# A change to a kernel

A Trainium2 kernel in Tile for eight cores. Each change is traced through the code before it is run; then its result is given, and at the end why.

## The inputs

From the reference program:

~~~python
kernel_name = 'mk_seq_postln_d2_jaxref_r8_7d7fcf'
~~~

The reference program's inputs, by name, type and shape, before any split over the cores:

~~~text
L0_attn_x: bfloat16 [8, 256, 128]
L0_attn_Wq: bfloat16 [128, 128]
L0_attn_bq: bfloat16 [128]
L0_attn_Wk: bfloat16 [128, 128]
L0_attn_bk: bfloat16 [128]
L0_attn_Wv: bfloat16 [128, 128]
L0_attn_bv: bfloat16 [128]
L0_attn_Wo: bfloat16 [128, 128]
L0_attn_bo: bfloat16 [128]
L0_ffn_Ws: bfloat16 [128, 8]
L0_ffn_bs: bfloat16 [8]
L0_ffn_W1: bfloat16 [8, 128, 512]
L0_ffn_b1: bfloat16 [8, 512]
L0_ffn_W2: bfloat16 [8, 512, 128]
L0_ffn_b2: bfloat16 [8, 128]
L1_attn_Wq: bfloat16 [128, 128]
L1_attn_bq: bfloat16 [128]
L1_attn_Wl: bfloat16 [128, 32]
L1_attn_bl: bfloat16 [32]
L1_attn_Wk: bfloat16 [32, 128]
L1_attn_bk: bfloat16 [128]
L1_attn_Wv: bfloat16 [32, 128]
L1_attn_bv: bfloat16 [128]
L1_attn_Wo: bfloat16 [128, 128]
L1_attn_bo: bfloat16 [128]
L1_ffn_keys: bfloat16 [16, 128]
L1_ffn_w1: bfloat16 [16, 512, 128]
L1_ffn_b1: bfloat16 [16, 512]
L1_ffn_w2: bfloat16 [16, 128, 512]
L1_ffn_b2: bfloat16 [16, 128]
L1_ffn_rw: bfloat16 [16, 128]
L1_ffn_rb: bfloat16 [16]
~~~

## The kernel

This version passes the check below. Parts that the changes do not touch are left out, as marked.

~~~python
import contextlib
import numpy as np
import ml_dtypes
import concourse.bass as bass
from concourse import mybir
from concourse.masks import make_identity
F32 = mybir.dt.float32
BF = mybir.dt.bfloat16
F16 = mybir.dt.float16
I32 = mybir.dt.int32
AF = mybir.ActivationFunctionType
OP = mybir.AluOpType
AX = mybir.AxisListType
ET = mybir.EngineType
NH, HD, D, T2, P = 16, 8, 128, 2, 128
E0, E1, F = 8, 16, 512
NITER, NC_ = 4, 32
SC = float(1.0 / np.sqrt(8.0))
ALL8 = [list(range(8))]
def input_shard_spec():
    ax = ("core_a", "core_b", "hbm")
    return {
        "L0_attn_x": (ax, None, None),
        "L1_ffn_w1": (ax, None, None),
        "L1_ffn_w2": (ax, None, None),
        "L1_ffn_b1": (ax, None),
    }
def _tables():
    ident = np.eye(P, dtype=np.float32)
    pos = np.arange(256, dtype=np.float32).reshape(P, T2)
# ... lines 31 to 33 left out
    cosT = np.tile(np.cos(emb).transpose(2, 1, 0), (NH, 1, 1)).reshape(P, 256)
    sinT = np.tile(np.sin(emb).transpose(2, 1, 0), (NH, 1, 1)).reshape(P, 256)
    ct = np.concatenate([cosT, sinT], 1).astype(np.float32)
    pp = np.arange(P)
# ... lines 38 to 41 left out
    sp = np.zeros((P, 2, 4, P), np.float32)
    for h in range(NH):
        gg, j = h // 4, h % 4
# ... lines 45 to 52 left out
def kernel(tc, ins, outs):
# ... lines 54 to 62 left out
    EXPLN = "natural_log_exp_and_others"
    st = contextlib.ExitStack()
    with st:
        cp = st.enter_context(tc.sbuf_pool(name="const", bufs=1))
        wk = st.enter_context(tc.sbuf_pool(name="work", bufs=1))
        st.enter_context(tc.manual_schedule(engines={ET.PE, ET.Activation, ET.DVE, ET.Pool}))
        s.preload_act_table_set(EXPLN)
        xt = cp.tile([P, T2, D], BF, name="xt")
        wn = cp.tile([P, 4, D], BF, name="wn")
        cb = cp.tile([P, 128], BF, name="cb")
        cs = cp.tile([P, 8, 128], BF, name="cs")
        ct = cp.tile([P, 2, 256], F32, name="ct")
        cf = cp.tile([P, cf_np.shape[1]], F32, name="cf")
        brow = cp.tile([1, 5, D], BF, name="brow")
        W1 = cp.tile([P, E0, F], BF, name="W1")
        W1b = cp.tile([P, E0, F], BF, name="W1b")
        W2 = cp.tile([P, E0, 4, D], BF, name="W2")
        chh = cp.tile([P, NC_], F16, name="chh")
        ws0 = cp.tile([P, 2, E0], BF, name="ws0")
        b20 = cp.tile([E0, D], BF, name="b20")
        w1n = cp.tile([P, 2, 4, D], BF, name="w1n")
        w2n = cp.tile([P, 2, F], BF, name="w2n")
        b1T1 = cp.tile([P, 2, 4], BF, name="b1T1")
        wq1 = cp.tile([P, 2, D], BF, name="wq1")
        wl1 = cp.tile([P, 2, 32], BF, name="wl1")
        for t_ in (ws0, wq1, wl1):
            v.memset(t_[:, 1], 0.0)
        wkv = cp.tile([33, 2, D], BF, name="wkv")
        wo1 = cp.tile([P, D], BF, name="wo1")
        keys = cp.tile([E1, D], BF, name="keys")
        rw = cp.tile([E1, D], BF, name="rw")
        rb = cp.tile([E1, 1], BF, name="rb")
        b21 = cp.tile([E1, D], BF, name="b21")
# ... lines 96 to 105 left out
        def load_folded(t_, w, b):
            sy.dma_start(out=t_[0:127, 0], in_=ins[w][0:127, :])
            sy.dma_start(out=t_[0:127, 1], in_=ins[w][127:128, :].to_broadcast(t_[0:127, 1].shape))
            sy.dma_start(out=t_[127:128, 0], in_=ins[b][None, :])
        load_folded(ws0, "L0_ffn_Ws", "L0_ffn_bs")
        sy.dma_start(out=cf[:], in_=cfd[:, :])
        def load_W1(h):
            es = slice(h * 4, h * 4 + 4)
            sy.dma_start(out=W1[0:127, es], in_=ins["L0_ffn_W1"][es, 0:127].rearrange("e d f -> d e f"))
        def load_W1b(h):
            es = slice(h * 4, h * 4 + 4)
            sy.dma_start(
                out=W1b[0:127, es], in_=ins["L0_ffn_W1"][es, 127, :][None].to_broadcast([127, 4, F])
            )
# ... lines 120 to 140 left out
        idb = cb[:]
        frac = cf[:, 0:1]
        e8c = cf[:, 1:2]
        idf = cf[:, 2:130]
        wrm = cp.tile([P, 256], BF, name="wrm")
        v.memset(wrm[:], 0.0)
        ones_b = cp.tile([1, 256], BF, name="ones_b")
        v.memset(ones_b[:], 1.0)
        eps = cp.tile([P, 1], F32, name="eps")
        v.memset(eps[:], 1e-5)
        ones_c = cp.tile([P, 1], BF, name="ones_c")
        v.memset(ones_c[:], 1.0)
        wlT = cp.tile([33, P], BF, name="wlT")
        v.memset(wlT[32:33, :], 0.0)
        v.memset(wlT[32:33, 127:128], 1.0)
        vaug = cp.tile([P, T2, NH, 9], BF, name="vaug")
        v.memset(vaug[:, :, :, 8:9], 1.0)
        xa = []
        for i in range(3):
            t_ = cp.tile([P, T2, D], BF if i == 1 else F32, name=f"xa{i}")
            g.memset(t_[:, :, 127:128], 1.0)
            xa.append(t_)
        xr = [cp.tile([P, T2, D], F32, name=f"xr{i}") for i in range(3)]
        xc = cp.tile([P, T2, 1], F32, name="xc")
        def full_x(l):
            g.tensor_copy(xr[l][:, :, 0:127], xa[l][:, :, 0:127])
            g.tensor_copy(xr[l][:, :, 127:128], xc[:])
        wqp = cp.tile([P, NH, 32], BF, name="wqp")
        wkp = cp.tile([P, NH, 32], BF, name="wkp")
        g.memset(wqp[:], 0.0)
        g.memset(wkp[:], 0.0)
        def fold_w1(i):
            es = slice(i * 2, i * 2 + 2)
            g.tensor_tensor(W1[0:127, es], W1[0:127, es], W1b[0:127, es], OP.subtract)
        g.dma_start(out=b1T1[:], in_=ins["L1_ffn_b1"].rearrange("e (p c) -> p e c", c=4))
        def fold_w1n():
            a = w1n[:].rearrange("p e c d -> p (e c) d")
            g.tensor_tensor(
                a[:, :, 0:127], a[:, :, 0:127], a[:, :, 127:128].to_broadcast([P, 8, 127]), OP.subtract
            )
            g.tensor_copy(a[:, :, 127], b1T1[:].rearrange("p e c -> p (e c)"))
# ... lines 182 to 184 left out
        w12o = cp.tile([P, 2, 8, P], BF, name="w12o")
        w12 = cp.tile([P, E1, 8, P], BF, name="w12")
        ps = st.enter_context(tc.psum_pool(name="ps", bufs=1))
        def mt(shape, dt, name):
            return ps.tile(shape, dt, tag="m", name=name, bufs=3)
        def bg(shape, name, dt=F32):
            return ps.tile(shape, dt, tag="big", name=name, bufs=2)
        def sg(shape, dt, name):
            return ps.tile(shape, dt, tag="po", name=name, bufs=1)
        class Prep:
            def __init__(self, k):
                self.k, self.n = k, 0
            def half(self):
                if self.n == 0:
                    self.pt = mt([P, 2, 4, P], BF, "prep")
                e, k = self.n, self.k
                for c in range(4):
                    src = w1n[:, e, c, :] if k == 0 else w2n[:, e, :].rearrange("d (p c) -> d c p", c=4)[:, c, :]
                    pe.transpose(self.pt[:, e, c, :], src, idb)
                self.n += 1
                if self.n == 2:
                    v.tensor_copy(w12o[:, :, 4 * k : 4 * k + 4, :], self.pt[:])
        def warm(t_, n):
            for i in range(n):
                pe.matmul(t_[:, 0:256], wrm[:, 0:128], wrm[:], start=True, stop=True, skip_group_check=True)
        qkT = [cp.tile([P, 8, T2, P], BF, name=f"qkT{l}") for l in range(2)]
        PT = cp.tile([P, NH, T2, T2, P], BF, name="PT")
        chk = cp.tile([P, 2, 32], F32, name="chk")
        flag = [cp.tile([1, 1], I32, name=f"flag{l}") for l in range(2)]
        def scores(kq, qof, u):
            gg, pr = u // 2, u % 2
            pb = bg([P, 2, T2, 256], "pb")
            for kt in range(2):
                for jj in range(2):
                    j = pr * 2 + jj
                    r = slice(32 * j, 32 * j + 32)
                    pe.matmul(
                        pb[:, jj, kt, :],
                        kq[r, 4 + gg, kt, :],
                        qof(r, gg),
                        start=(kt == 0),
                        stop=(kt == 1),
                        skip_group_check=True,
                        tile_position=(32 * j, 0),
                    )
            return pb
        def probs_times_v(kq, va, qof, first, fill):
            po = sg([P, T2, NH, 16], F32, "po")
            pbs = list(first)
            for u in range(len(pbs), 2):
                pbs.append(scores(kq, qof, u))
            for u in range(8):
                h0 = u * 2
                s.activation(PT[:, h0 : h0 + 2], pbs[u][:], AF.Exp, scale=SC)
                if u < 6:
                    pbs.append(scores(kq, qof, u + 2))
                for h in (h0, h0 + 1):
                    for t in range(2):
                        for kt in range(2):
                            pe.matmul(
                                po[:, t, h, 0:9],
                                PT[:, h, kt, t, :],
                                va[:, kt, h, :],
                                start=(kt == 0),
                                stop=(kt == 1),
                                skip_group_check=True,
                            )
                if u in fill:
                    fill[u]()
            return po
        def residual(res, bo):
            pp = mt([P, T2, D], F32, "pp")
            ppf = pp[:].rearrange("p t d -> p (t d)")
            pe.matmul(ppf, res[0], res[1].rearrange("p t d -> p (t d)"), start=True, stop=False, skip_group_check=True)
            pe.matmul(
                pp[:], ones_b[:, 0:128], bo[:, None, :].to_broadcast([1, T2, D]),
                start=False, stop=False, skip_group_check=True,
            )
            return pp
        def attn_out(po, wo, pp, flag_t, mid=None, mid2=None):
            ri = wk.tile([P, T2, NH], F32, name="ri", tag="ri", bufs=1)
            v.reciprocal(ri[:], po[:, :, :, 8])
            oo = wk.tile([P, T2, D], BF, name="oo", tag="oo", bufs=1)
            v.tensor_mul(
                oo[:].rearrange("p t (h d) -> p (t h) d", d=8),
                po[:].rearrange("p t h c -> p (t h) c")[:, :, 0:8],
                ri[:].rearrange("p t h -> p (t h)")[:, :, None].to_broadcast([P, 32, 8]),
            )
            if mid is not None:
                mid()
            pt = mt([P, T2, P], BF, "pt")
            for t in range(2):
                pe.transpose(pt[:, t, :], oo[:, t, :], idb)
            oT = wk.tile([P, T2, P], BF, name="oT", tag="oT", bufs=1)
            v.tensor_copy(oT[:], pt[:])
            if flag_t is not None:
                ck = wk.tile([P, 2, 32], BF, name="ck", tag="ck", bufs=1)
                cs_ = wk.tile([P, 1], F32, name="cs_", tag="cs_", bufs=1)
                csb = wk.tile([P, 1], BF, name="csb", tag="csb", bufs=1)
                v.tensor_copy(chk[:, 0], po[:, :, :, 8])
                v.tensor_copy(chk[:, 1], ri[:])
                v.tensor_scalar(ck[:], chk[:], 1e-30, None, OP.is_ge, OP.add, accum_out=cs_[:])
                v.tensor_copy(csb[:], cs_[:])
            if mid2 is not None:
                mid2()
            for t in range(2):
                pe.matmul(pp[:, t, :], oT[:, t, :], wo, start=False, stop=True, skip_group_check=True)
            if flag_t is not None:
                pf = mt([1, 1], F32, "pf")
                pe.matmul(pf[:], csb[:], ones_c[:], start=True, stop=True)
                s.copy(flag_t[:], pf[:])
            return pp
        def layernorm(y, dst, w=D, full=None, mid=None):
            bst = wk.tile([P, T2, 6], F32, name="bst", tag="bst", bufs=1)
            mv = wk.tile([P, T2, 2], F32, name="mv", tag="mv", bufs=2)
            rs = wk.tile([P, T2], F32, name="rs", tag="rs", bufs=2)
            for t in range(2):
                v.bn_stats(bst[:, t], y[:, t, :])
            for t in range(2):
                v.bn_aggr(mv[:, t], bst[:, t])
            if mid is not None:
                mid()
            s.activation(rs[:], mv[:, :, 1], AF.Ln, bias=eps[:])
            s.activation(rs[:], rs[:], AF.Exp, scale=-0.5)
            def apply(o, n):
                for t in range(2):
                    v.tensor_scalar(
                        o[:, t, 0:n], y[:, t, 0:n], mv[:, t, 0:1], rs[:, t : t + 1], OP.subtract, OP.mult
                    )
            apply(dst, w)
            if full is not None and full.shape[-1] == 1:
                for t in range(2):
                    v.tensor_scalar(
                        full[:, t], y[:, t, 127:128], mv[:, t, 0:1], rs[:, t : t + 1], OP.subtract, OP.mult
                    )
            elif full is not None:
                return lambda: apply(full, D)
        def safe_attention(l, kq, va, wo, bo, res, dst, full):
            v.tensor_scalar(kq[:, 4:8], kq[:, 4:8], e8c, None, OP.add)
            kqv = kq[:].rearrange("p (w g) t i -> p w g (t i)", w=2)
            vav = va[:].rearrange("p t (g j) c -> p t g (j c)", g=4)
            mp = wk.tile([P, T2, 4, 32], BF, name="mp", tag="mp", bufs=1)
            v.memset(mp[:], 0.0)
            kst = wk.tile([P, 2, 256], BF, name="kst", tag="kst", bufs=1)
            vst = wk.tile([P, T2, 36], BF, name="vst", tag="vst", bufs=1)
            pst = wk.tile([P, 4, T2, 256], BF, name="pst", tag="pst", bufs=1)
            po = wk.tile([P, T2, NH, 9], F32, name="pos", tag="pos", bufs=1)
            pov = po[:].rearrange("p t (g j) c -> p t g (j c)", g=4)
            with tc.For_i(0, 4, hint_engines=()) as gg:
# ... lines 334 to 368 left out
                for j in range(4):
                    for t in range(2):
                        for kt in range(2):
                            pe.matmul(
# ... lines 373 to 376 left out
                                stop=(kt == 1),
                                skip_group_check=True,
                            )
                v.tensor_copy(
                    pov[:, :, one, :].rearrange("p t o i -> p t (o i)"), pg[:].rearrange("p t j c -> p t (j c)")
                )
            y = attn_out(po, wo, residual(res, bo), None)
            layernorm(y, dst, 127, full)
        def load_flag(l):
            return nc.values_load(
                flag[l][:],
                engines=[ET.PE, ET.Activation, ET.DVE, ET.Pool, ET.SP],
                min_val=0,
                max_val=8192,
                skip_runtime_bounds_check_because="a count of 8192 comparisons",
            )
        def fallback(l, bad, *a):
            with tc.If(bad >= 8192, preferred_fallthrough_block=False, label=f"fb{l}") as c:
                pass
            with c.Else():
                s.preload_act_table_set(EXPLN)
                safe_attention(l, *a)
                if l == 1:
                    s.preload_act_table(AF.Gelu)
        wsf = cp.tile([P, E0], F32, name="wsf")
        wvp = cp.tile([P, D], BF, name="wvp")
        wg1 = cp.tile([P, E1], F32, name="wg1")
        dmy = bg([P, 512], "dmy")
        warm(dmy, 14)
        px = mt([P, 5, P], BF, "px")
        pA = mt([P, 2, 256], F32, "pA")
        pv = mt([P, T2, D], F32, "pv")
        xT = wk.tile([P, T2, P], BF, name="xT")
        wT0 = wk.tile([P, 3, D], BF, name="wT0")
        woT0 = cp.tile([P, D], BF, name="woT0")
        for t in range(2):
            pe.transpose(px[:, t, :], xt[:, t, :], idb)
        v.tensor_copy(xT[:], px[:, 0:2, :])
        warm(dmy, 2)
        for i in range(2):
            pe.transpose(px[:, 2 + i, :], wn[:, i, :], idb)
        v.tensor_copy(wT0[:, 0:2], px[:, 2:4, :])
        for i in range(2):
            pe.matmul(pA[:, i, :], brow[:, i, :], ones_b[:], start=(i == 0), stop=False, skip_group_check=True)
        warm(dmy, 1)
        for i in range(2):
            pe.matmul(pA[:, i, :], wT0[:, i, :], xT[:], start=False, stop=True, skip_group_check=True)
        tcs = wk.tile([P, 2, 2, 256], BF, name="tcs")
        for i in range(2):
            for a in range(2):
                v.tensor_tensor(tcs[:, i, a], pA[:, i, :], ct[:, a, :], OP.mult)
        pe.transpose(px[:, 4, :], wn[:, 2, :], idb)
        s.copy(wT0[:, 2], px[:, 4, :])
        pe.matmul(
            pv[:], ones_b[:, 0:128], brow[:, 2:3, :].to_broadcast([1, T2, D]),
            start=True, stop=False, skip_group_check=True,
        )
        for t in range(2):
            pe.matmul(pv[:, t, :], xT[:, t, :], wT0[:, 2, :], start=False, stop=True, skip_group_check=True)
        kq = qkT[0]
        qof = lambda r, gg: kq[r, gg, :, :]
        kqv = kq[:].rearrange("p (w g) t i -> p g w (t i)", w=2)
        def spread(gg, eng):
            sp = mt([P, 2, 256], F32, "sp")
            for i in range(2):
                for a in range(2):
                    pe.matmul(
                        sp[:, i, :], cs[:, a * 4 + gg, :], tcs[:, i, a],
                        start=(a == 0), stop=(a == 1), skip_group_check=True,
                    )
            eng(kqv[:, gg], sp[:])
        dmy = bg([P, 512], "dmy")
        for i, eng in enumerate((s.copy, v.tensor_copy)):
            sp0 = mt([P, 256], F32, "sp0")
            for a in range(2):
                pe.matmul(
                    sp0[:], cs[:, a * 4, :], tcs[:, i, a], start=(a == 0), stop=(a == 1), skip_group_check=True
                )
                if i == 0:
# ... lines 456 to 458 left out
        first = [scores(kq, qof, u) for u in range(2)]
        v.tensor_copy(vaug[:, :, :, 0:8], pv[:].rearrange("p t (h d) -> p t h d", d=8))
        spread(1, v.tensor_copy)
        spread(2, v.tensor_copy)
        def fill_wo():
            pw = mt([P, P], BF, "pw")
            pe.transpose(pw[:], wn[:, 3, :], idb)
            v.tensor_copy(woT0[:], pw[:])
            v.tensor_tensor(wsf[:], ws0[:, 0], ws0[:, 1], OP.subtract)
            v.tensor_tensor(wlf[:], wl1[:, 0], wl1[:, 1], OP.subtract)
        wlf = wk.tile([P, 32], BF, name="wlf")
        def fold_l1a():
            pwl = mt([32, P], BF, "pwl")
            pe.transpose(pwl[:], wlf[:], idb)
            v.tensor_copy(wlT[0:32, :], pwl[:])
            q3 = lambda i: wq1[:, i].rearrange("p (h d) -> p h d", d=8)
            v.tensor_tensor(wqp[:, :, 0:8], q3(0), q3(1), OP.subtract)
        def fold_l1b():
            pkv = mt([P, 2, D], F32, "pkv")
            pe.matmul(
                pkv[:].rearrange("p a d -> p (a d)"), wlT[:], wkv[:].rearrange("p a d -> p (a d)"),
                start=True, stop=True, skip_group_check=True,
            )
            v.tensor_copy(wkp[:, :, 0:8], pkv[:, 0, :].rearrange("p (h d) -> p h d", d=8))
            v.tensor_copy(wvp[:], pkv[:, 1, :])
        wgn = wk.tile([E1, P], F32, name="wgn")
        def fold_r1a():
            r2 = wk.tile([E1, P], F32, name="r2")
            kk = wk.tile([E1, P], F32, name="kk")
            k2 = wk.tile([E1, 1], F32, name="k2")
            v.scalar_tensor_tensor(r2[:], keys[:], 2.0, rw[:], OP.mult, OP.add)
            v.tensor_mul(kk[:], keys[:], keys[:])
            v.tensor_reduce(out=k2[:], in_=kk[:], axis=AX.X, op=OP.add)
            v.tensor_scalar(wgn[:, 0:127], r2[:, 0:127], r2[:, 127:128], None, OP.subtract)
            v.tensor_tensor(wgn[:, 127:128], rb[:], k2[:], OP.subtract)
        def fold_r1b():
            pg = mt([P, E1], F32, "pg")
            pe.transpose(pg[:], wgn[:], idf[0:E1, 0:E1])
            v.tensor_copy(wg1[:], pg[:])
        pps = []
        fill = {
            0: lambda: spread(3, v.tensor_copy),
            1: lambda: (fill_wo(), p1.half()),
            2: lambda: (p1.half()),
            3: lambda: (fold_l1a(), p0.half()),
            4: lambda: (p0.half(), fold_r1a(), fold_l1b()),
            5: lambda: (pps.append(residual((idb, xt[:]), brow[:, 3, :])), fold_r1b()),
            6: lambda: None,
        }
        p1, p0 = Prep(1), Prep(0)
        po = probs_times_v(kq, vaug, qof, first, fill)
        dmy = bg([P, 512], "dmy")
        y = attn_out(po, woT0[:], pps[0], flag[0], mid=lambda: warm(dmy, 4), mid2=lambda: warm(dmy, 2))
        warm(dmy, 3)
        layernorm(y, xa[0], 127, xc)
        bad = load_flag(0)
        fallback(0, bad, qkT[0], vaug, woT0[:], brow[:, 3, :], (idb, xt[:]), xa[0], xc)
        warm(sg([P, 512], F32, "dmy"), 4)
        full_x(0)
        ptx = mt([P, T2, P], F32, "ptx")
        for t in range(2):
            pe.transpose(ptx[:, t, :], xa[0][:, t, :], idf)
        x1Tf = wk.tile([P, T2, P], F32, name="x1Tf")
        x1T = wk.tile([P, T2, P], BF, name="x1T")
# ... lines 523 to 527 left out
        mx = wk.tile([P, T2], F32, name="mx")
        v.tensor_reduce(out=mx[:], in_=pr0[:], axis=AX.X, op=OP.max, negate=True)
        el = wk.tile([P, T2, E0], F32, name="el")
        sm = wk.tile([P, T2], F32, name="sm")
# ... lines 532 to 534 left out
        rsm = wk.tile([P, T2], F32, name="rsm")
        v.reciprocal(rsm[:], sm[:])
        pet = cp.tile([P, E0, T2], F32, name="pet")
        pte = pet[:].rearrange("p e t -> p t e")
        v.tensor_tensor(pte, el[:], rsm[:, :, None].to_broadcast([P, T2, E0]), OP.mult)
        mine = cp.tile([P, 8, T2], F32, name="mine")
        with tc.collective(replica_groups=ALL8, shared_outs=[mine[:]], sems=1) as cc:
            (recv,) = cc.sems
            cc.remote_dma_broadcast_einops(mine[:], pet[:], remote_sem=recv, rearrange="R p S f -> S p R f")
            cc.wait_inc(recv, 16, acquire=[mine[:]])
        def up(e):
            hT = wk.tile([P, 4, 256], BF, name="hT", tag="hT", bufs=3)
            w1e = W1[:, e, :].rearrange("d (p c) -> d c p", c=4)
            for hf in range(2):
                ph = mt([P, 2, 256], F32, "ph")
                for c in range(2):
                    pe.matmul(
                        ph[:, c, :], w1e[:, hf * 2 + c, :], x1T[:], start=True, stop=True, skip_group_check=True
                    )
                s.activation(hT[:, hf * 2 : hf * 2 + 2, :], ph[:], AF.Gelu_apprx_tanh)
            return hT
        def down(e, hT):
            pe_out = pout[e // 4][:, e % 4] if e < 6 else pout[2][:, e - 6]
            for t in range(2):
                for c in range(4):
                    pe.matmul(
                        pe_out[:, t, :],
                        hT[:, c, t * 128 : t * 128 + 128],
                        W2[:, e, c, :],
                        start=(c == 0),
                        stop=(c == 3),
                        skip_group_check=True,
                    )
        hs = [up(0)]
        pout = [bg([P, 4, T2, D], f"out{i}") for i in range(2)]
        warm(sg([P, 512], F32, "dmy"), 8)
        pE = sg([P, 4, P], F32, "pE")
        mcol = mine[:].rearrange("p s t -> p (s t)").rearrange("p (c j) -> p j c", j=4)
        mrep = wk.tile([P, 4, 4, NC_], F32, name="mrep")
        lo = wk.tile([P, 1], F32, name="lo")
        v.memset(lo[:], 0.0)
        thr = wk.tile([P, 1], F32, name="thr")
        v.tensor_copy(thr[:], frac)
        for j in range(4):
            v.tensor_copy(mrep[:, j], mcol[:, j, :, None].to_broadcast([P, 4, NC_]))
            pe.transpose(pE[:, j, :], mrep[:, j], idf)
        junk = wk.tile([P, 512], BF, name="junk")
        def search(it):
            Wn = (NC_ + 1.0) ** -(it + 1)
            cnt = wk.tile([P, 1], F16, name="cnt", tag="cnt", bufs=2)
            with nc.allow_low_precision(reason="counts up to 512 are exact in fp16"):
                v.tensor_scalar(
                    junk[:], pE[:].rearrange("p j i -> p (j i)"), thr[:], None, OP.is_ge, OP.add, accum_out=cnt[:]
                )
            pre = wk.tile([P, 1], F32, name="pre", tag="pre", bufs=2)
            if it < NITER - 1:
                v.scalar_tensor_tensor(pre[:], frac, Wn, lo[:], OP.mult, OP.add)
            pc = mt([P, NC_], F32, "pc")
            pe.matmul(pc[:], cnt[:].to_broadcast([P, P]), chh[:], start=True, stop=True)
            n = wk.tile([P, 1], F32, name="n", tag="n", bufs=2)
            j4 = wk.tile([P, NC_], F32, name="j4", tag="j4", bufs=2)
            v.tensor_scalar(j4[:], pc[:], 255.5, None, OP.is_ge, OP.add, accum_out=n[:])
            if it < NITER - 1:
                v.scalar_tensor_tensor(thr[:], n[:], Wn, pre[:], OP.mult, OP.add)
            v.scalar_tensor_tensor(lo[:], n[:], Wn, lo[:], OP.mult, OP.add)
        for e in range(E0):
            if e + 1 < E0:
                hs.append(up(e + 1))
            if e == 2:
                search(1)
            if e == 5:
                search(3)
                pout.append(sg([P, 2, T2, D], F32, "out2"))
            down(e, hs[e])
            if e == 0:
                search(0)
            if e == 3:
                search(2)
        thr8 = cp.tile([P, 8, 1], F32, name="thr8")
        with tc.collective(replica_groups=ALL8, shared_outs=[thr8[:]], sems=1) as cc:
            (recv,) = cc.sems
            cc.remote_dma_broadcast_einops(thr8[:], lo[:], remote_sem=recv, repeat="R p f -> S p R f")
            cc.wait_inc(recv, 16, acquire=[thr8[:]])
        with tc.collective(replica_groups=ALL8, shared_outs=[w12[:]], sems=1) as cc:
            (recv,) = cc.sems
            cc.remote_dma_broadcast_einops(
                w12[:].rearrange("p (r e) c f -> p r (e c f)", r=8), w12o[:].rearrange("p e c f -> p (e c f)"),
                remote_sem=recv, repeat="R p f -> S p R f",
            )
            cc.wait_inc(recv, 16, acquire=[w12[:]])
        py = mt([P, T2, D], F32, "py")
        pyf = py[:].rearrange("p t d -> p (t d)")
        pe.matmul(pyf, idf, xr[0][:].rearrange("p t d -> p (t d)"), start=True, stop=False, skip_group_check=True)
        wgt = wk.tile([P, T2, E0], F32, name="wgt")
        v.tensor_tensor(wgt[:], pte, thr8[:].rearrange("p e o -> p o e").to_broadcast([P, T2, E0]), OP.is_ge)
        v.tensor_mul(wgt[:], wgt[:], pte)
        pwt = mt([E0, T2, P], F32, "pwt")
        for t in range(2):
            pe.transpose(pwt[:, t, :], wgt[:, t, :], idf)
        wgT = wk.tile([E0, T2, P], BF, name="wgT")
        tmps = {}
        def scale_v(e0, ne):
            src = pout[e0 // 4][:, e0 % 4 : e0 % 4 + ne] if e0 < 6 else pout[2][:, e0 - 6 : e0 - 6 + ne]
            t_ = wk.tile([P, ne, T2, D], BF, name=f"tmp{e0}")
            v.tensor_tensor(
                t_[:],
                src,
                wgt[:, :, e0 : e0 + ne].rearrange("p t e -> p e t")[:, :, :, None].to_broadcast([P, ne, T2, D]),
                OP.mult,
            )
            for i in range(ne):
                tmps[e0 + i] = t_[:, i]
        def scale_s(e):
            t_ = wk.tile([P, T2, D], BF, name=f"tmp{e}")
            for t in range(2):
                s.activation(t_[:, t, :], pout[e // 4][:, e % 4, t, :], AF.Identity, scale=wgt[:, t, e : e + 1])
            tmps[e] = t_[:]
        def add_up(e, stop=False):
            pe.matmul(
                pyf, idb, tmps[e].rearrange("p t d -> p (t d)"), start=False, stop=stop, skip_group_check=True
            )
        s.preload_act_table_set(EXPLN)
        v.tensor_copy(wgT[:], pwt[:])
        scale_v(0, 2)
        scale_v(2, 2)
        scale_v(4, 1)
        scale_s(5)
        scale_v(6, 2)
        for t in range(2):
            pe.matmul(py[:, t, :], wgT[:, t, :], b20[:], start=False, stop=False, skip_group_check=True)
        for e in (0, 1, 2, 3, 4, 5, 6, 7):
            add_up(e, e == 7)
        late = layernorm(py, xa[1], 127, xr[1])
        warm(bg([P, 512], "dmy"), 8)
        x2T = wk.tile([P, T2, P], BF, name="x2T")
        ptx = mt([P, T2, P], BF, "ptx2")
        for t in range(2):
            pe.transpose(ptx[:, t, :], xa[1][:, t, :], idb)
        v.tensor_copy(x2T[:], ptx[:])
        dmy = bg([P, 512], "dmy")
        warm(dmy, 2)
        kq1 = qkT[1]
        qof1 = lambda r, gg: kq1[r, gg, :, :]
        def project(gg, eng):
            pqk = mt([P, 2, 256], F32, "pqk")
            pe.matmul(pqk[:, 0], wqp[:, gg * 4 : gg * 4 + 4, :], x2T[:], start=True, stop=True, skip_group_check=True)
            pe.matmul(pqk[:, 1], wkp[:, gg * 4 : gg * 4 + 4, :], x2T[:], start=True, stop=True, skip_group_check=True)
            eng(kq1[:].rearrange("p (w g) t i -> p g w (t i)", w=2)[:, gg], pqk[:])
        for i, (w_, eng) in enumerate(((wqp, s.copy), (wkp, v.tensor_copy))):
            pqk0 = mt([P, 256], F32, "pqk0")
            pe.matmul(pqk0[:], w_[:, 0:4, :], x2T[:], start=True, stop=True, skip_group_check=True)
            eng(kq1[:].rearrange("p (w g) t i -> p g w (t i)", w=2)[:, 0, i], pqk0[:])
        pv = mt([P, T2, D], F32, "pv1")
        for t in range(2):
            pe.matmul(pv[:, t, :], x2T[:, t, :], wvp[:], start=True, stop=True, skip_group_check=True)
        warm(dmy, 3)
        first = [scores(kq1, qof1, u) for u in range(2)]
        v.tensor_copy(vaug[:, :, :, 0:8], pv[:].rearrange("p t (h d) -> p t h d", d=8))
        project(1, v.tensor_copy)
        project(2, v.tensor_copy)
        late()
        pps = []
        fill = {
            0: lambda: project(3, v.tensor_copy),
            3: lambda: pps.append(residual((idf, xr[1][:]), brow[:, 4, :])),
        }
        po = probs_times_v(kq1, vaug, qof1, first, fill)
        dmy = bg([P, 512], "dmy")
        y = attn_out(po, wo1[:], pps[0], flag[1], mid=lambda: warm(dmy, 4), mid2=lambda: warm(dmy, 2))
        warm(dmy, 3)
        layernorm(y, xa[2], 127, xc)
        s.preload_act_table(AF.Gelu)
        bad = load_flag(1)
        fallback(1, bad, qkT[1], vaug, wo1[:], brow[:, 4, :], (idf, xr[1][:]), xa[2], xc)
        warm(sg([P, 512], F32, "dmy"), 4)
        full_x(2)
        ptx = mt([P, T2, P], F32, "ptx3")
        for t in range(2):
            pe.transpose(ptx[:, t, :], xa[2][:, t, :], idf)
        x3Tf = wk.tile([P, T2, P], F32, name="x3Tf")
        x3T = wk.tile([P, T2, P], BF, name="x3T")
        s.copy(x3T[:], ptx[:])
        v.tensor_copy(x3Tf[:], ptx[:])
        def up1(e):
            hT = wk.tile([P, 4, 256], BF, name="hT", tag="hT", bufs=3)
            for hf in range(2):
                sh = [P, 2, 256]
                ph = sg(sh, F32, "ph4") if (2 * e + hf) % 4 == 3 else mt(sh, F32, "ph4")
                for c in range(2):
                    pe.matmul(
                        ph[:, c, :], w12[:, e, 2 * hf + c, :], x3T[:], start=True, stop=True, skip_group_check=True
                    )
                s.activation(hT[:, 2 * hf : 2 * hf + 2], ph[:], AF.Gelu)
            return hT
        hs = [up1(0), up1(1)]
        pr1 = bg([P, T2, E1], "pr1")
        for t in range(2):
            pe.matmul(pr1[:, t, :], x3Tf[:, t, :], wg1[:], start=True, stop=True, skip_group_check=True)
        lg = wk.tile([P, T2, E1], F32, name="lg")
        v.tensor_copy(lg[:], pr1[:])
        m8 = wk.tile([P, T2, 8], F32, name="m8")
        for t in range(2):
            v.max(m8[:, t, :], lg[:, t, :])
        ex = wk.tile([P, T2, E1], F32, name="ex")
        v.tensor_tensor(ex[:], lg[:], m8[:, :, 0:1].to_broadcast([P, T2, E1]), OP.subtract)
        s.activation(ex[:], ex[:], AF.Tanh, scale=0.5)
        w1g = wk.tile([P, T2, E1], F32, name="w1g")
        v.tensor_tensor(w1g[:], lg[:], m8[:, :, 3:4].to_broadcast([P, T2, E1]), OP.is_ge)
        den = wk.tile([P, T2, E1], F32, name="den")
# ... lines 744 to 747 left out
        sm1 = wk.tile([P, T2], F32, name="sm1")
        v.tensor_reduce(out=sm1[:], in_=w1g[:], axis=AX.X, op=OP.add)
        rsm1 = wk.tile([P, T2], F32, name="rsm1")
        v.reciprocal(rsm1[:], sm1[:])
        v.tensor_tensor(w1g[:], w1g[:], rsm1[:, :, None].to_broadcast([P, T2, E1]), OP.mult)
        y = wk.tile([P, T2, D], F32, name="ysum")
        def down1(e):
            po = bg([P, T2, D], "po1")
            for c in range(4):
                for t in range(2):
                    pe.matmul(
                        po[:, t, :],
                        hs[e][:, c, t * 128 : t * 128 + 128],
                        w12[:, e, 4 + c, :],
                        start=(c == 0 and t == 0),
                        stop=(c == 3),
                        skip_group_check=True,
                    )
            return po
        pos = []
        for e in range(E1):
            pos.append(down1(e))
            if e + 2 < E1:
                hs.append(up1(e + 2))
            if e == 2:
                pwT = bg([E1, T2, P], "pwT")
                for t in range(2):
                    pe.transpose(pwT[:, t, :], w1g[:, t, :], idf)
                wT1 = wk.tile([E1, T2, P], BF, name="wT1")
                v.tensor_copy(wT1[:], pwT[:])
            if e == 4:
                pb2 = bg([P, T2, D], "pb2")
                for t in range(2):
                    pe.matmul(pb2[:, t, :], wT1[:, t, :], b21[:], start=True, stop=True, skip_group_check=True)
            if e >= 1:
                for ee in (0, 1) if e == 1 else (e,):
                    for t in range(2):
                        v.scalar_tensor_tensor(
                            y[:, t, :], pos[ee][:, t, :], w1g[:, t, ee : ee + 1],
                            (xr[2] if ee == 0 else y)[:, t, :], OP.mult, OP.add,
                        )
            if e == 4:
                v.tensor_tensor(y[:], y[:], pb2[:], OP.add)
        s.preload_act_table_set(EXPLN)
        yo = cp.tile([P, T2, D], BF, name="yo")
        layernorm(y, yo)
        gath = cp.tile([P, 8, T2 * D], BF, name="gath")
        with tc.collective(replica_groups=ALL8, shared_outs=[gath[:]], sems=1) as cc:
# ... lines 796 to 798 left out
            )
            cc.wait_inc(recv, 16, acquire=[gath[:]])
        sy.dma_start(out=out[:, :, :].rearrange("r (p t) d -> p r (t d)", t=2), in_=gath[:])
~~~

## The check

Each version is built for the chip and then run in the instruction-level simulator with its race detector on. The run must end, and the outputs must be finite and agree with the reference within bounds. A version can fail by a data race, a semaphore race, a deadlock, NaN or inf, wrong values, a read of memory that it has not written, or a refusal by the build. The simulator fills memory that was never written with NaN and refuses most reads of bytes that still belong to an earlier tile. Tile gives a tile its slot at its first write; tiles of one tag take their slots in the order in which the code first writes them, while other ready work may be reordered; a deadlock over slots is found when the kernel is built.

## Change 1, to the kernel above

~~~diff
--- before.py
+++ after.py
@@ -161,10 +161,9 @@
             g.memset(t_[:, :, 127:128], 1.0)
             xa.append(t_)
         xr = [cp.tile([P, T2, D], F32, name=f"xr{i}") for i in range(3)]
-        xc = cp.tile([P, T2, 1], F32, name="xc")
         def full_x(l):
+            v.tensor_reduce(out=xr[l][:, :, 127], in_=xa[l][:, :, 0:127], axis=AX.X, op=OP.add, negate=True)
             g.tensor_copy(xr[l][:, :, 0:127], xa[l][:, :, 0:127])
-            g.tensor_copy(xr[l][:, :, 127:128], xc[:])
         wqp = cp.tile([P, NH, 32], BF, name="wqp")
         wkp = cp.tile([P, NH, 32], BF, name="wkp")
         g.memset(wqp[:], 0.0)
@@ -270,6 +269,8 @@
                 po[:].rearrange("p t h c -> p (t h) c")[:, :, 0:8],
                 ri[:].rearrange("p t h -> p (t h)")[:, :, None].to_broadcast([P, 32, 8]),
             )
+            if callable(pp):
+                pp = pp()
             if mid is not None:
                 mid()
             pt = mt([P, T2, P], BF, "pt")
@@ -312,14 +313,9 @@
                         o[:, t, 0:n], y[:, t, 0:n], mv[:, t, 0:1], rs[:, t : t + 1], OP.subtract, OP.mult
                     )
             apply(dst, w)
-            if full is not None and full.shape[-1] == 1:
-                for t in range(2):
-                    v.tensor_scalar(
-                        full[:, t], y[:, t, 127:128], mv[:, t, 0:1], rs[:, t : t + 1], OP.subtract, OP.mult
-                    )
-            elif full is not None:
+            if full is not None:
                 return lambda: apply(full, D)
-        def safe_attention(l, kq, va, wo, bo, res, dst, full):
+        def safe_attention(l, kq, va, wo, bo, res, dst):
             v.tensor_scalar(kq[:, 4:8], kq[:, 4:8], e8c, None, OP.add)
             kqv = kq[:].rearrange("p (w g) t i -> p w g (t i)", w=2)
             vav = va[:].rearrange("p t (g j) c -> p t g (j c)", g=4)
@@ -381,7 +377,7 @@
                     pov[:, :, one, :].rearrange("p t o i -> p t (o i)"), pg[:].rearrange("p t j c -> p t (j c)")
                 )
             y = attn_out(po, wo, residual(res, bo), None)
-            layernorm(y, dst, 127, full)
+            layernorm(y, dst, 127)
         def load_flag(l):
             return nc.values_load(
                 flag[l][:],
@@ -403,7 +399,8 @@
         wg1 = cp.tile([P, E1], F32, name="wg1")
         dmy = bg([P, 512], "dmy")
         warm(dmy, 14)
-        px = mt([P, 5, P], BF, "px")
+        px = mt([P, T2, P], BF, "px")
+        pw_ = bg([P, 3, P], "pw_", BF)
         pA = mt([P, 2, 256], F32, "pA")
         pv = mt([P, T2, D], F32, "pv")
         xT = wk.tile([P, T2, P], BF, name="xT")
@@ -411,11 +408,11 @@
         woT0 = cp.tile([P, D], BF, name="woT0")
         for t in range(2):
             pe.transpose(px[:, t, :], xt[:, t, :], idb)
-        v.tensor_copy(xT[:], px[:, 0:2, :])
-        warm(dmy, 2)
+        v.tensor_copy(xT[:], px[:])
+        warm(dmy, 1)
         for i in range(2):
-            pe.transpose(px[:, 2 + i, :], wn[:, i, :], idb)
-        v.tensor_copy(wT0[:, 0:2], px[:, 2:4, :])
+            pe.transpose(pw_[:, i, :], wn[:, i, :], idb)
+        v.tensor_copy(wT0[:, 0:2], pw_[:, 0:2, :])
         for i in range(2):
             pe.matmul(pA[:, i, :], brow[:, i, :], ones_b[:], start=(i == 0), stop=False, skip_group_check=True)
         warm(dmy, 1)
@@ -425,8 +422,8 @@
         for i in range(2):
             for a in range(2):
                 v.tensor_tensor(tcs[:, i, a], pA[:, i, :], ct[:, a, :], OP.mult)
-        pe.transpose(px[:, 4, :], wn[:, 2, :], idb)
-        s.copy(wT0[:, 2], px[:, 4, :])
+        pe.transpose(pw_[:, 2, :], wn[:, 2, :], idb)
+        s.copy(wT0[:, 2], pw_[:, 2, :])
         pe.matmul(
             pv[:], ones_b[:, 0:128], brow[:, 2:3, :].to_broadcast([1, T2, D]),
             start=True, stop=False, skip_group_check=True,
@@ -436,15 +433,19 @@
         kq = qkT[0]
         qof = lambda r, gg: kq[r, gg, :, :]
         kqv = kq[:].rearrange("p (w g) t i -> p g w (t i)", w=2)
-        def spread(gg, eng):
-            sp = mt([P, 2, 256], F32, "sp")
-            for i in range(2):
+        sps = {}
+        def spread(gg, eng, part=(0, 1)):
+            if 0 in part:
+                sps[gg] = mt([P, 2, 256], F32, "sp")
+            sp = sps[gg]
+            for i in part:
                 for a in range(2):
                     pe.matmul(
                         sp[:, i, :], cs[:, a * 4 + gg, :], tcs[:, i, a],
                         start=(a == 0), stop=(a == 1), skip_group_check=True,
                     )
-            eng(kqv[:, gg], sp[:])
+            if 1 in part:
+                eng(kqv[:, gg], sp[:])
         dmy = bg([P, 512], "dmy")
         for i, eng in enumerate((s.copy, v.tensor_copy)):
             sp0 = mt([P, 256], F32, "sp0")
@@ -464,6 +465,7 @@
             pw = mt([P, P], BF, "pw")
             pe.transpose(pw[:], wn[:, 3, :], idb)
             v.tensor_copy(woT0[:], pw[:])
+        def fill_fold():
             v.tensor_tensor(wsf[:], ws0[:, 0], ws0[:, 1], OP.subtract)
             v.tensor_tensor(wlf[:], wl1[:, 0], wl1[:, 1], OP.subtract)
         wlf = wk.tile([P, 32], BF, name="wlf")
@@ -497,24 +499,26 @@
             v.tensor_copy(wg1[:], pg[:])
         pps = []
         fill = {
-            0: lambda: spread(3, v.tensor_copy),
-            1: lambda: (fill_wo(), p1.half()),
-            2: lambda: (p1.half()),
-            3: lambda: (fold_l1a(), p0.half()),
-            4: lambda: (p0.half(), fold_r1a(), fold_l1b()),
-            5: lambda: (pps.append(residual((idb, xt[:]), brow[:, 3, :])), fold_r1b()),
-            6: lambda: None,
+            0: lambda: spread(3, None, (0,)),
+            1: lambda: spread(3, v.tensor_copy, (1,)),
+            2: lambda: (p1.half(), fill_fold()),
+            3: lambda: (p1.half(), fill_wo()),
+            4: lambda: (p0.half(), fold_l1a(), fold_r1a()),
+            5: lambda: p0.half(),
+            6: lambda: (fold_l1b(), fold_r1b()),
         }
         p1, p0 = Prep(1), Prep(0)
         po = probs_times_v(kq, vaug, qof, first, fill)
         dmy = bg([P, 512], "dmy")
-        y = attn_out(po, woT0[:], pps[0], flag[0], mid=lambda: warm(dmy, 4), mid2=lambda: warm(dmy, 2))
-        warm(dmy, 3)
-        layernorm(y, xa[0], 127, xc)
+        y = attn_out(
+            po, woT0[:], lambda: residual((idb, xt[:]), brow[:, 3, :]), flag[0],
+            mid=lambda: warm(dmy, 4), mid2=lambda: warm(dmy, 3),
+        )
+        warm(dmy, 4)
+        layernorm(y, xa[0], 127)
         bad = load_flag(0)
-        fallback(0, bad, qkT[0], vaug, woT0[:], brow[:, 3, :], (idb, xt[:]), xa[0], xc)
+        fallback(0, bad, qkT[0], vaug, woT0[:], brow[:, 3, :], (idb, xt[:]), xa[0])
         warm(sg([P, 512], F32, "dmy"), 4)
-        full_x(0)
         ptx = mt([P, T2, P], F32, "ptx")
         for t in range(2):
             pe.transpose(ptx[:, t, :], xa[0][:, t, :], idf)
@@ -537,6 +541,7 @@
         pet = cp.tile([P, E0, T2], F32, name="pet")
         pte = pet[:].rearrange("p e t -> p t e")
         v.tensor_tensor(pte, el[:], rsm[:, :, None].to_broadcast([P, T2, E0]), OP.mult)
+        full_x(0)
         mine = cp.tile([P, 8, T2], F32, name="mine")
         with tc.collective(replica_groups=ALL8, shared_outs=[mine[:]], sems=1) as cc:
             (recv,) = cc.sems
@@ -570,14 +575,12 @@
         warm(sg([P, 512], F32, "dmy"), 8)
         pE = sg([P, 4, P], F32, "pE")
         mcol = mine[:].rearrange("p s t -> p (s t)").rearrange("p (c j) -> p j c", j=4)
-        mrep = wk.tile([P, 4, 4, NC_], F32, name="mrep")
         lo = wk.tile([P, 1], F32, name="lo")
         v.memset(lo[:], 0.0)
         thr = wk.tile([P, 1], F32, name="thr")
         v.tensor_copy(thr[:], frac)
         for j in range(4):
-            v.tensor_copy(mrep[:, j], mcol[:, j, :, None].to_broadcast([P, 4, NC_]))
-            pe.transpose(pE[:, j, :], mrep[:, j], idf)
+            pe.transpose(pE[:, j, :], mcol[:, j, :, None].to_broadcast([P, 4, NC_]), idf)
         junk = wk.tile([P, 512], BF, name="junk")
         def search(it):
             Wn = (NC_ + 1.0) ** -(it + 1)
@@ -597,6 +600,28 @@
             if it < NITER - 1:
                 v.scalar_tensor_tensor(thr[:], n[:], Wn, pre[:], OP.mult, OP.add)
             v.scalar_tensor_tensor(lo[:], n[:], Wn, lo[:], OP.mult, OP.add)
+        def share_thr():
+            thr8 = cp.tile([P, 8, 1], F32, name="thr8")
+            with tc.collective(replica_groups=ALL8, shared_outs=[thr8[:]], sems=1) as cc:
+                (recv,) = cc.sems
+                cc.remote_dma_broadcast_einops(thr8[:], lo[:], remote_sem=recv, repeat="R p f -> S p R f")
+                cc.wait_inc(recv, 16, acquire=[thr8[:]])
+            with tc.collective(replica_groups=ALL8, shared_outs=[w12[:]], sems=1) as cc:
+                (recv,) = cc.sems
+                cc.remote_dma_broadcast_einops(
+                    w12[:].rearrange("p (r e) c f -> p r (e c f)", r=8), w12o[:].rearrange("p e c f -> p (e c f)"),
+                    remote_sem=recv, repeat="R p f -> S p R f",
+                )
+                cc.wait_inc(recv, 16, acquire=[w12[:]])
+            return thr8
+        def gates():
+            wgt = wk.tile([P, T2, E0], F32, name="wgt")
+            v.tensor_tensor(wgt[:], pte, thr8[:].rearrange("p e o -> p o e").to_broadcast([P, T2, E0]), OP.is_ge)
+            v.tensor_mul(wgt[:], wgt[:], pte)
+            pwt = mt([E0, T2, P], F32, "pwt")
+            for t in range(2):
+                pe.transpose(pwt[:, t, :], wgt[:, t, :], idf)
+            return wgt, pwt
         for e in range(E0):
             if e + 1 < E0:
                 hs.append(up(e + 1))
@@ -605,32 +630,21 @@
             if e == 5:
                 search(3)
                 pout.append(sg([P, 2, T2, D], F32, "out2"))
+            if e == 7:
+                wgt, pwt = gates()
             down(e, hs[e])
+            if e == 4:
+                py = mt([P, T2, D], F32, "py")
+                pyf = py[:].rearrange("p t d -> p (t d)")
+                pe.matmul(
+                    pyf, idf, xr[0][:].rearrange("p t d -> p (t d)"), start=True, stop=False, skip_group_check=True
+                )
+            if e == 6:
+                thr8 = share_thr()
             if e == 0:
                 search(0)
             if e == 3:
                 search(2)
-        thr8 = cp.tile([P, 8, 1], F32, name="thr8")
-        with tc.collective(replica_groups=ALL8, shared_outs=[thr8[:]], sems=1) as cc:
-            (recv,) = cc.sems
-            cc.remote_dma_broadcast_einops(thr8[:], lo[:], remote_sem=recv, repeat="R p f -> S p R f")
-            cc.wait_inc(recv, 16, acquire=[thr8[:]])
-        with tc.collective(replica_groups=ALL8, shared_outs=[w12[:]], sems=1) as cc:
-            (recv,) = cc.sems
-            cc.remote_dma_broadcast_einops(
-                w12[:].rearrange("p (r e) c f -> p r (e c f)", r=8), w12o[:].rearrange("p e c f -> p (e c f)"),
-                remote_sem=recv, repeat="R p f -> S p R f",
-            )
-            cc.wait_inc(recv, 16, acquire=[w12[:]])
-        py = mt([P, T2, D], F32, "py")
-        pyf = py[:].rearrange("p t d -> p (t d)")
-        pe.matmul(pyf, idf, xr[0][:].rearrange("p t d -> p (t d)"), start=True, stop=False, skip_group_check=True)
-        wgt = wk.tile([P, T2, E0], F32, name="wgt")
-        v.tensor_tensor(wgt[:], pte, thr8[:].rearrange("p e o -> p o e").to_broadcast([P, T2, E0]), OP.is_ge)
-        v.tensor_mul(wgt[:], wgt[:], pte)
-        pwt = mt([E0, T2, P], F32, "pwt")
-        for t in range(2):
-            pe.transpose(pwt[:, t, :], wgt[:, t, :], idf)
         wgT = wk.tile([E0, T2, P], BF, name="wgT")
         tmps = {}
         def scale_v(e0, ne):
@@ -653,19 +667,22 @@
             pe.matmul(
                 pyf, idb, tmps[e].rearrange("p t d -> p (t d)"), start=False, stop=stop, skip_group_check=True
             )
+        scale_v(0, 2)
+        scale_s(4)
+        scale_s(5)
+        scale_v(2, 2)
+        s.copy(wgT[:], pwt[:])
         s.preload_act_table_set(EXPLN)
-        v.tensor_copy(wgT[:], pwt[:])
-        scale_v(0, 2)
-        scale_v(2, 2)
-        scale_v(4, 1)
-        scale_s(5)
-        scale_v(6, 2)
+        scale_v(6, 1)
+        scale_v(7, 1)
+        for e in (0, 1, 4, 2, 3, 5):
+            add_up(e)
         for t in range(2):
             pe.matmul(py[:, t, :], wgT[:, t, :], b20[:], start=False, stop=False, skip_group_check=True)
-        for e in (0, 1, 2, 3, 4, 5, 6, 7):
+        for e in (6, 7):
             add_up(e, e == 7)
         late = layernorm(py, xa[1], 127, xr[1])
-        warm(bg([P, 512], "dmy"), 8)
+        warm(bg([P, 512], "dmy"), 12)
         x2T = wk.tile([P, T2, P], BF, name="x2T")
         ptx = mt([P, T2, P], BF, "ptx2")
         for t in range(2):
@@ -684,30 +701,44 @@
             pqk0 = mt([P, 256], F32, "pqk0")
             pe.matmul(pqk0[:], w_[:, 0:4, :], x2T[:], start=True, stop=True, skip_group_check=True)
             eng(kq1[:].rearrange("p (w g) t i -> p g w (t i)", w=2)[:, 0, i], pqk0[:])
+        first = [scores(kq1, qof1, u) for u in range(2)]
         pv = mt([P, T2, D], F32, "pv1")
         for t in range(2):
             pe.matmul(pv[:, t, :], x2T[:, t, :], wvp[:], start=True, stop=True, skip_group_check=True)
-        warm(dmy, 3)
-        first = [scores(kq1, qof1, u) for u in range(2)]
         v.tensor_copy(vaug[:, :, :, 0:8], pv[:].rearrange("p t (h d) -> p t h d", d=8))
         project(1, v.tensor_copy)
         project(2, v.tensor_copy)
         late()
         pps = []
+        def res_half(t):
+            if t == 0:
+                pps.append((mt([P, 512], F32, "dmy"), mt([P, T2, D], F32, "pp")))
+            pe.matmul(pps[0][1][:, t, :], idf, xr[1][:, t, :], start=(t == 0), stop=False, skip_group_check=True)
+        def res_bias():
+            pp = pps[0][1]
+            pe.matmul(
+                pp[:], ones_b[:, 0:128], brow[:, 4, None, :].to_broadcast([1, T2, D]),
+                start=False, stop=False, skip_group_check=True,
+            )
+            return pp
         fill = {
             0: lambda: project(3, v.tensor_copy),
-            3: lambda: pps.append(residual((idf, xr[1][:]), brow[:, 4, :])),
+            1: lambda: res_half(0),
+            2: lambda: res_half(1),
+            3: lambda: warm(pps[0][0], 2),
+            4: lambda: warm(pps[0][0], 2),
+            5: lambda: warm(pps[0][0], 2),
+            6: lambda: warm(pps[0][0], 2),
         }
         po = probs_times_v(kq1, vaug, qof1, first, fill)
         dmy = bg([P, 512], "dmy")
-        y = attn_out(po, wo1[:], pps[0], flag[1], mid=lambda: warm(dmy, 4), mid2=lambda: warm(dmy, 2))
-        warm(dmy, 3)
-        layernorm(y, xa[2], 127, xc)
+        y = attn_out(po, wo1[:], res_bias, flag[1], mid=lambda: warm(dmy, 5), mid2=lambda: warm(dmy, 3))
+        warm(dmy, 4)
+        layernorm(y, xa[2], 127)
         s.preload_act_table(AF.Gelu)
         bad = load_flag(1)
-        fallback(1, bad, qkT[1], vaug, wo1[:], brow[:, 4, :], (idf, xr[1][:]), xa[2], xc)
+        fallback(1, bad, qkT[1], vaug, wo1[:], brow[:, 4, :], (idf, xr[1][:]), xa[2])
         warm(sg([P, 512], F32, "dmy"), 4)
-        full_x(2)
         ptx = mt([P, T2, P], F32, "ptx3")
         for t in range(2):
             pe.transpose(ptx[:, t, :], xa[2][:, t, :], idf)
@@ -715,6 +746,7 @@
         x3T = wk.tile([P, T2, P], BF, name="x3T")
         s.copy(x3T[:], ptx[:])
         v.tensor_copy(x3Tf[:], ptx[:])
+        full_x(2)
         def up1(e):
             hT = wk.tile([P, 4, 256], BF, name="hT", tag="hT", bufs=3)
             for hf in range(2):
@@ -726,12 +758,12 @@
                     )
                 s.activation(hT[:, 2 * hf : 2 * hf + 2], ph[:], AF.Gelu)
             return hT
-        hs = [up1(0), up1(1)]
+        hs = [up1(0)]
         pr1 = bg([P, T2, E1], "pr1")
         for t in range(2):
             pe.matmul(pr1[:, t, :], x3Tf[:, t, :], wg1[:], start=True, stop=True, skip_group_check=True)
-        lg = wk.tile([P, T2, E1], F32, name="lg")
-        v.tensor_copy(lg[:], pr1[:])
+        lg = pr1
+        hs.append(up1(1))
         m8 = wk.tile([P, T2, 8], F32, name="m8")
         for t in range(2):
             v.max(m8[:, t, :], lg[:, t, :])
@@ -752,7 +784,11 @@
         v.tensor_tensor(w1g[:], w1g[:], rsm1[:, :, None].to_broadcast([P, T2, E1]), OP.mult)
         y = wk.tile([P, T2, D], F32, name="ysum")
         def down1(e):
-            po = bg([P, T2, D], "po1")
+            if e < 4 and e % 2:
+                po = pos[e - 1][1]
+            else:
+                po = bg([P, 2 if e < 4 else 1, T2, D], "po1")
+            full, po = po, po[:, e % 2 if e < 4 else 0]
             for c in range(4):
                 for t in range(2):
                     pe.matmul(
@@ -763,30 +799,30 @@
                         stop=(c == 3),
                         skip_group_check=True,
                     )
-            return po
+            return po, full
         pos = []
         for e in range(E1):
             pos.append(down1(e))
             if e + 2 < E1:
                 hs.append(up1(e + 2))
-            if e == 2:
+            if e == 4:
                 pwT = bg([E1, T2, P], "pwT")
                 for t in range(2):
                     pe.transpose(pwT[:, t, :], w1g[:, t, :], idf)
                 wT1 = wk.tile([E1, T2, P], BF, name="wT1")
                 v.tensor_copy(wT1[:], pwT[:])
-            if e == 4:
+            if e == 5:
                 pb2 = bg([P, T2, D], "pb2")
                 for t in range(2):
                     pe.matmul(pb2[:, t, :], wT1[:, t, :], b21[:], start=True, stop=True, skip_group_check=True)
-            if e >= 1:
-                for ee in (0, 1) if e == 1 else (e,):
+            if e >= 3:
+                for ee in (0, 1, 2, 3) if e == 3 else (e,):
                     for t in range(2):
                         v.scalar_tensor_tensor(
-                            y[:, t, :], pos[ee][:, t, :], w1g[:, t, ee : ee + 1],
+                            y[:, t, :], pos[ee][0][:, t, :], w1g[:, t, ee : ee + 1],
                             (xr[2] if ee == 0 else y)[:, t, :], OP.mult, OP.add,
                         )
-            if e == 4:
+            if e == 5:
                 v.tensor_tensor(y[:], y[:], pb2[:], OP.add)
         s.preload_act_table_set(EXPLN)
         yo = cp.tile([P, T2, D], BF, name="yo")
~~~

### Trace

1. Hunks in order.
- `xc` goes. `full_x` now does a DVE `tensor_reduce` into column 127 and a Pool copy into columns 0:127 of `xr[l]`.
- `attn_out` accepts a callable `pp`. `layernorm` and `safe_attention` lose the `xc` path.
- `px` shrinks, and a new `pw_` (tag "big") holds the weight transposes.
- `spread` can be split into parts, `fill_fold` is split from `fill_wo`, and the layer-0 `fill` is reordered.
- `full_x(0)` moves after `pet`. `mrep` goes, and `pe.transpose` reads `mine` through a broadcast.
- `share_thr`, `gates` and `py` move into the expert loop. The scaling and `add_up` order changes.
- Layer 1: `pv` comes after `scores`, with `res_half`, `res_bias` and a `dmy` of tag "m".
- `lg` becomes the PSUM tile `pr1`. `down1` pairs experts 0 to 3, two in one tile. `pwT`, `pb2` and the accumulation move later.

2. PSUM space. "big" is at most `[P, 4, T2, D]` F32, 4096 bytes or two banks, times 2 slots. "m" is one bank times 3, "po" one bank. That is 8 banks. `pw_` takes 768 bytes, the layer-1 `dmy` 2048, the paired `po1` 2*2*128*4 = 2048. No tag's maximum grows.

3. `full_x`: is the value right? Layernorm without weights gives 128 values summing to zero, so column 127 is minus the sum of columns 0:127. The reduce has `op=OP.add, negate=True` over `xa[l][:, :, 0:127]`, leaving out the 1.0 of column 127. `xa[0]` and `xa[2]` are F32, so rounding is small. The call stands after `fallback`, so a rewritten `xa` is the one read. The columns written by DVE and Pool are disjoint, all in SBUF. Readers: `py` at e == 4 for `xr[0]`, and the e == 3 accumulation for `xr[2]`, both later in the code. `xr[1]` still comes from `late()`, as `if full is not None` returns the lambda.

4. Opening. "big" first writes run `dmy`, `pw_`, second `dmy`, `pb`, `pb`. The second `dmy` needs the first one's slot, whose last use is `warm(dmy, 1)`, earlier on PE. The first `pb` can take `pw_`'s slot after `s.copy(wT0[:, 2], pw_[:, 2, :])`; that copy waits only for an earlier transpose. Lines 456 to 458 are left out; they follow that copy in the code. No cycle appears.

5. Split `spread(3)`. Fill 0 writes `sp[:, 0]`, fill 1 writes `sp[:, 1]` and copies. The start at i=1 clears bits over the bank, but i=0 is already complete and, as the Trainium skill's PSUM page states, bits are cleared and not data. `eng=None` is not called because of `if 1 in part`. Scores with gg=3 begin at u+2=6, called at u=4, after fill 1.

6. Other layer-0 fills.
- `wlf` is written in fill 2 and transposed in fill 4. `wlT` is complete before `fold_l1b` in 6. `wgn` is written in 4 and read in 6. `woT0` is written in 3 and used in `attn_out`.
- "m" runs: sp, p1.pt (2 to 3), pw, p0.pt (4 to 5), pwl, pkv, pg, pp, pt, pf. At most three are live, each freed by an earlier DVE copy, except pp, which lives on through `layernorm`; pt and pf use the other two.
- `residual` is now called inside `attn_out` before `wo` accumulates. Its first matmul has `start=True` over all 256 columns, so the group is whole. The fallback passes a tile, which goes past the `callable` test.

7. `pe.transpose` on `mcol[:, j, :, None].to_broadcast([P, 4, NC_])`. Is it legal? The shape equals the old `mrep[:, j]`; the pattern is steps 4 and 0 elements, F32, with all 128 partitions from dim 0. `cnt[:].to_broadcast([P, P])` in this kernel already feeds TensorE with step 0, and the skill pages cited bar no such step in a later dim. Who writes the bytes? The collective, with `cc.wait_inc(recv, 16, acquire=[mine[:]])` ahead of the reads, and Tile tracks `mine` for PE too.

8. Expert loop, middle and end.
- e=4: after `down(4)`, `py` takes one "m" slot and keeps it. Two remain.
- e=5: `up(6)` uses two `ph`, then `search(3)` uses `pc`; ACT frees each `ph`, DVE frees `pc`. `lo` is final here.
- e=6: `up(7)`, `down(6)`, then `thr8 = share_thr()`. Its inputs are `lo` and `w12o`, both earlier.
- e=7: `gates()` reads the outer `thr8`, bound at e=6. DVE waits for the peers' `lo`; a peer's `lo` does not depend on e=7 anywhere. `pwt` takes a slot, and no "m" write follows before `s.copy(wgT[:], pwt[:])`. No loop of waits across cores.
- `py`'s `start=True` opens its own bank; each later matmul has start False, and only `add_up(7)` stops it. All eight experts and `b20` are added once: 0,1,4,2,3,5, bias, 6,7.

9. Scaling. `scale_v(6, 1)` takes `pout[2][:, 0:1]`, and `scale_v(7, 1)` takes `[:, 1:2]`. `scale_s(4)` reads `pout[1][:, 0]`. DVE and ACT touch different banks: `pout[0]` and `pout[2]` against `pout[1]`. Identity and Copy run before `preload_act_table_set(EXPLN)`. The Trainium skill's ScalarE page lists copy and identity as filler in every set, so the gelu set serves them.

10. Layer 1. `py` stays live until `late()`, so ptx2, two pqk0, pv1, pqk(1), pqk(2) use two slots, each freed by a copy ahead of `late()` in DVE order. `res_half(0)` has start True and clears the bank; `res_half(1)` has start False and finds its bits clear, so it overwrites. `res_bias` then adds to both. The tuple creates `dmy` before `pp`, but `pp` is written first, in fill 1, and `dmy` in fill 3. Then pp, dmy, pt need three slots, and pf takes `dmy`'s or `pt`'s. `brow[:, 4, None, :]` is [1,1,128], broadcast to [1,2,128].

11. `lg = pr1`: DVE reads PSUM F32 in `v.max`, subtract and is_ge; the second input `m8` is SBUF, so one PSUM input each. Lines 744 to 747 are left out and are not judged.

12. `down1` by hand.
- e=0 takes the big slot beside `pr1`, part 0. e=1 reuses `pos[0][1]`, part 1: its start clears the whole bank, expert 0 is complete and its data stays, and t=1 at c=0 overwrites.
- e=2 needs `pr1`'s slot, freed after the DVE is_ge, which waits on nothing later of PE. e=3 is part 1 of that tile.
- DVE at e=3 reads experts 0 to 3, freeing both. e=4: tile, then `pwT` in the other slot, freed by the `wT1` copy that precedes expert 4's add on DVE.
- e=5: tile and `pb2` take the two slots as `pwT` and expert 4 leave; `y` adds `pb2`. e=15: one tile, read and freed.
The waits always point backwards, and the unpaired index is 0.

13. Weighing. No fault was met. The riskiest new access is `gates()` reading `thr8` inside the loop while `py` holds an "m" slot; `if e == 6: thr8 = share_thr()` with its `wait_inc` on `thr8` closes it. Next is the shared bank of `down1`, closed by `start=(c == 0 and t == 0)` coming after the previous expert's last matmul. The left-out lines leave small doubt. The forecast is that the version passes.

Verdict before the run: it passes the check (chance of passing: 88 in 100).

### Result

The version was refused by the build.

~~~text
AssertionError: matmul: the stationary operand (lhsT) lowers to [[16, 128], [4, 4], [0, 32]], which must be a [K, M] pattern with exactly one free dimension (got 3 dims including the partition dim); slice or rearrange lhsT so its free dims merge (the compiler back end: "RHS AP can only have one free dimension")
~~~

## Trying a fix

The build refuses a stationary operand of pattern [[16, 128], [4, 4], [0, 32]]. This is `mcol[:, j, :, None].to_broadcast([P, 4, NC_])`, the input of `pe.transpose` into `pE`. A partition row of `mine` has 8*2 = 16 elements; `c` steps 4 with count 4, and the repeat steps 0 with count 32. They do not merge here, since the outer step 4 is not 32*0, so two free dims remain where one is allowed. Step 7 accepted the pattern by analogy with `cnt[:].to_broadcast([P, P])`, which has one free dim. The change caused this by dropping `mrep`. The repair must supply 128 evenly stepped columns. The DVE copy into `mrep[:, j]` does so: its dims merge to step 1, count 128. A reordered view cannot, since repeated values need the inner step 0. No other changed transpose or matmul at the printed places has an unmergeable stationary operand.

~~~diff
--- before.py
+++ after.py
@@ -576,4 +576,5 @@
         pE = sg([P, 4, P], F32, "pE")
         mcol = mine[:].rearrange("p s t -> p (s t)").rearrange("p (c j) -> p j c", j=4)
+        mrep = wk.tile([P, 4, 4, NC_], F32, name="mrep")
         lo = wk.tile([P, 1], F32, name="lo")
         v.memset(lo[:], 0.0)
@@ -581,5 +582,6 @@
         v.tensor_copy(thr[:], frac)
         for j in range(4):
-            pe.transpose(pE[:, j, :], mcol[:, j, :, None].to_broadcast([P, 4, NC_]), idf)
+            v.tensor_copy(mrep[:, j], mcol[:, j, :, None].to_broadcast([P, 4, NC_]))
+            pe.transpose(pE[:, j, :], mrep[:, j], idf)
         junk = wk.tile([P, 512], BF, name="junk")
         def search(it):
~~~

Each transpose again reads a dense 128-column row, as in the version that passed. `mrep` costs 4*4*32*4 = 2048 bytes per partition of SBUF; `xc` and `lg` remain removed, and the `tmp` tiles keep their total, so space should suffice. The copies wait only for `mine`. The refusal came before slot allocation and simulation, so a slot deadlock or race in the moved collectives or the paired `down1` could still appear; recounting the tags finds none. Chance of passing: 80 in 100.

The patched version passed the check.

The run confirms the restored `mrep` copy. The check passes (the patched version was not run on a chip), and no slot deadlock or race appeared in the moved collectives or the paired `down1`. The patch cures the fault for the check. It gives up one part of the change, the removal of the four DVE copies. "repeated values need the inner step 0" is too narrow: with the repeat outermost, steps 0 and 4 do not merge either. "The repair must supply 128 evenly stepped columns" is too strict: the message also names slicing `lhsT`, which was not tried.

## Why change 1 failed

The data of `pe.transpose` is loaded as the stationary operand, and the build takes that operand only with one free dimension; the rule comes from the message. M is 4*32 = 128, so the size is not at issue. Before the change, DVE took the broadcast as its source and PE read only `mrep[:, j]`, whose free pairs `[32, 4]` and `[1, 32]` are dense and merge.

On a chip. The build refuses this version, so no program exists and nothing reaches a chip.

The trace in hindsight. Step 7 went wrong. It found the right access and computed "steps 4 and 0 elements", then closed it with "the skill pages cited bar no such step in a later dim", which takes not having met a rule for permission. "The shape equals the old `mrep[:, j]`" compared shapes where the access pattern decides.

In the printed code, other stationary operands show the contrast: `wqp[:, gg * 4 : gg * 4 + 4, :]` merges to one run of 128, and `w1e[:, hf * 2 + c, :]` is one strided dimension.

Step 13 named `gates()` the riskiest access and left the changed `pe.transpose` operand out of its weighing. The patched version passed with `gates()` and the shared bank of `down1` unchanged, so the run showed no second fault. Two smaller slips changed nothing in the outcome: step 6 has every "m" tile but `pp` freed by a DVE copy, although `pf` is read by `s.copy`, and step 10 puts every freeing copy in DVE order, although the first `pqk0` is also read by `s.copy`.

To carry over. When a change hands a broadcast or rearranged view to `pe.transpose` as data, or to a matmul as `lhsT`, write out its step and count pairs and check that the free dimensions merge into one.
